# A change to a kernel

A Trainium2 kernel in raw Bass. Each change is traced through the code before it is run; then its result is given, and at the end why.

## The inputs

The reference program's inputs, by name, type and shape:

~~~text
x: float32 [8, 128, 512]
ctx_4096: float32 [8, 128, 512]
mask_BxSxS2_ff1: float32 [8, 128, 128]
g_xattn: float32 [2]
g_ffn: float32 [2]
L0_ffn_w_gate: float32 [1376, 512]
L0_ffn_w_up: float32 [1376, 512]
L0_ffn_w_down: float32 [512, 1376]
L1_xattn_wq: float32 [512, 4096]
L1_xattn_wk: float32 [512, 1024]
L1_xattn_wv: float32 [512, 1024]
L1_xattn_wo: float32 [4096, 512]
L1_ffn_W_base: float32 [512, 512]
L1_ffn_b_base: float32 [512]
L1_ffn_W_router: float32 [8, 512]
L1_ffn_b_router: float32 [8]
L1_ffn_lora_A: float32 [8, 512, 16]
L1_ffn_lora_B: float32 [8, 16, 512]
~~~

## The kernel

This version passes the check below. Parts that the changes do not touch are left out, as marked.

~~~python
from contextlib import ExitStack
import concourse.bass as bass
from concourse import mybir
from concourse.alu_op_type import AluOpType as ALU
ACT = mybir.ActivationFunctionType
F32 = mybir.dt.float32
F32R = mybir.dt.float32r
BF16 = mybir.dt.bfloat16
FP8 = mybir.dt.float8e4
I32 = mybir.dt.int32
AX_X = mybir.AxisListType.X
P = 128
B = 8
S = 128
T = B * S
D = 512
C = D // P
HQ, G, DH = 32, 8, 128
R = HQ // G
HALF = T // 2
INTER = 1376
IC = -(-INTER // P)
ILAST = INTER - (IC - 1) * P
BLK = 32
E, RANK = 8, 16
EPS = 1e-5
EXP_BITS = 0x7F800000
TINY = 2.0 ** -100
L0_SCALE = float(S) ** -0.5
L1_SCALE = float(DH) ** -0.5
BIG = 1.5e38
def build(nc, x, ctx_in, mask, g_xattn, g_ffn, w_gate, w_up, w_down, wq, wk, wv, wo,
          W_base, b_base, W_router, b_router, lora_A, lora_B, table, out):
    kt_dram = nc.dram_tensor("kt_scratch", (G, DH, T), F32).ap()
    v_dram = nc.dram_tensor("v_scratch", (B, S, G * DH), F32).ap()
    xf = x
    root = ExitStack()
    with root:
        def sem(name):
            return root.enter_context(nc.semaphore(name))
        def alloc(stack, name, shape, dt):
            return stack.enter_context(nc.sbuf_tensor(name, shape, dt))
        def bank(stack, name, shape, dt):
            return stack.enter_context(nc.psum_tensor(name, shape, dt))
# ... lines 45 to 49 left out
        neg_half = alloc(root, "neg_half", [P, 1], F32)
        x_res = alloc(root, "x_res", [P, B, D], F32)
        mask_lim = alloc(root, "mask_lim", [P, B, S], F32)
        xT_hi = alloc(root, "xT_hi", [P, C, T], F32R)
# ... lines 54 to 74 left out
        def load_wq(sp, g, h):
            sp.dma_start(wq_raw[:, h, :, :],
                         wq[:, bass.ds((g * R + h) * DH, DH)].rearrange("(c p) n -> p c n", p=P)).then_inc(s_wqraw[h], 16)
        wo_first = [buf[:, i * D:(i + 1) * D] for buf in (kt_sb[:, 1, :], raw0[:, 3 * T:4 * T]) for i in range(2)]
        s_wofirst = sem("s_wofirst")
        def load_kv_heads(sp, par, g):
            sp.dma_start(kt_sb[:, par, :], kt_dram[bass.ds(g, 1), :, :].rearrange("a p t -> p (a t)")).then_inc(s_kv[par], 16)
            sp.dma_start(v_sb[:, par, :, :], v_dram[:, :, bass.ds(g * DH, DH)].rearrange("b p d -> p b d"))\
              .then_inc(s_kv[par], 16)
# ... lines 84 to 89 left out
        def by_seq(ap):
            return ap.rearrange("p (b s) -> p b s", s=S)
        def over_seqs(tab_ap):
            return tab_ap.unsqueeze(1).broadcast_to([P, B // 2, S])
        def wq_split_hi(act, w, h):
            act.wait_ge(s_wqraw[h], 4 * (w - h) + 16)
            act.activation(wq_hi[:, h, :, :], wq_raw[:, h, :, :], ACT.Copy).then_inc(s_wqhi, 1)
        def wq_split_lo(dve, w, h):
            dve.wait_ge(s_wqhi, w + 1)
            dve.tensor_tensor(wq_lo[:, h, :, :], wq_raw[:, h, :, :], wq_hi[:, h, :, :].bitcast(F32),
                              ALU.subtract).then_inc(s_wqlo, 1)
# ... lines 101 to 135 left out
        def need(eng, s, value):
            if not isinstance(value, int) or value > 0:
                eng.wait_ge(s, value)
        dve_n = [0]
        def mark(ins):
            dve_n[0] += 1
            ins.then_inc(s_dve, 1)
            return dve_n[0]
        def link(dve, ins):
            dve.wait_ge(s_dve, mark(ins))
        def by_chunk(ap):
            return ap.rearrange("p (c s) -> p c s", c=C)
        ln_n = [0, 0, 0]
        ln_slot = [[0, 0], [0, 0]]
        def ln_stats(dve, src, slot=0):
            need(dve, s_rstd, ln_slot[0][slot])
            link(dve, dve.bn_stats(stats[:, slot, :], src))
            link(dve, dve.bn_aggr(mv[:, slot, :], stats[:, slot, :]))
            dve.tensor_scalar(ve[:, slot, 0:1], mv[:, slot, 1:2], EPS, None, ALU.add).then_inc(s_var, 1)
            dve.tensor_scalar(ve[:, slot, 1:2], mv[:, slot, 0:1], -1.0, None, ALU.mult).then_inc(s_var, 1)
            ln_n[0] += 1
            ln_slot[0][slot] = ln_n[0]
        def ln_root(pool, slot=0):
            need(pool, s_applied, ln_slot[1][slot])
            ln_n[1] += 1
            ln_slot[1][slot] = ln_n[1]
            pool.wait_ge(s_var, 2 * ln_n[1])
            pool.tensor_tensor(rn[:, slot, 0:1], ve[:, slot, 0:1], neg_half[:, :], ALU.pow).then_inc(s_root, 1)
            pool.wait_ge(s_root, ln_n[1])
            pool.tensor_tensor(rn[:, slot, 1:2], ve[:, slot, 1:2], rn[:, slot, 0:1], ALU.mult).then_inc(s_rstd, 1)
        def ln_apply(act, src, dst, slot=0):
            ln_n[2] += 1
            act.wait_ge(s_rstd, ln_n[2])
            act.activation(dst, src, ACT.Identity, bias=rn[:, slot, 1:2], scale=rn[:, slot, 0:1]).then_inc(s_applied, 1)
        with ExitStack() as mid:
            wguT = alloc(mid, "wguT", [P, 2, C, INTER], BF16)
            wdT = alloc(mid, "wdT", [P, IC, D], BF16)
            NBX = D // BLK
            xs = alloc(mid, "xs", [P, 3, NBX], F32)
            x_w = qT[:, 1, 0, :]
            x_8 = qT[:, 1, 1, 0:D // 4].bitcast(FP8)
            x_q = alloc(mid, "x_q", [P, D], BF16)
            s_xsc, s_xw, s_x8 = sem("s_xsc"), sem("s_xw"), sem("s_x8")
            s_xq, s_xqT, s_xqTc = sem("s_xq"), sem("s_xqT"), sem("s_xqTc")
            def to_blocks(ap):
                return ap.rearrange("p (n k) -> p n k", k=BLK)
            def over_block(sc, j, n):
                return sc[:, j, :].unsqueeze(2).broadcast_to([P, n // BLK, BLK])
            def input_norms(b):
                return B + b + 1 + max(b - 4, 0)
            def input_norm(act, b):
                need(act, s_xw, b)
                ln_apply(act, x_res[:, b, :], xn[:, :], 0)
            def input_units(pool, b):
                pool.wait_ge(s_xsc, b + 1)
                need(pool, s_x8, b)
                pool.tensor_tensor(to_blocks(x_w), to_blocks(xn[:, :]), over_block(xs, 2, D), ALU.mult).then_inc(s_xw, 1)
            def input_back(pool, b):
                pool.wait_ge(s_x8, b + 1)
                need(pool, s_xqT, b)
                pool.tensor_tensor(to_blocks(x_q[:, :]), to_blocks(x_8), over_block(xs, 1, D), ALU.mult).then_inc(s_xq, 1)
            def exponent_scale(dve, sc):
                link(dve, dve.tensor_scalar(sc[:, 1, :].bitcast(I32), sc[:, 0, :].bitcast(I32), EXP_BITS, None,
                                            ALU.bitwise_and))
                link(dve, dve.tensor_scalar(sc[:, 1, :], sc[:, 1, :], TINY, 16.0, ALU.max, ALU.mult))
                return dve.reciprocal(sc[:, 2, :], sc[:, 1, :])
            def input_max(dve, b):
                dve.wait_ge(s_applied, input_norms(b))
                need(dve, s_xq, b)
                return mark(dve.tensor_reduce(xs[:, 0, :], to_blocks(xn[:, :]), AX_X, ALU.max, apply_absolute_value=True))
            def input_scale(dve, a):
                dve.wait_ge(s_dve, a)
                exponent_scale(dve, xs).then_inc(s_xsc, 1)
            def input_round(dve, b):
                dve.wait_ge(s_xw, b + 1)
                need(dve, s_xq, b)
                dve.tensor_scalar(x_8, x_w, 7.5 / 64, -7.5 / 64, ALU.min, ALU.max,
                                  saturate=False).then_inc(s_x8, 1)
            with ExitStack() as st:
                ctx_sb = raw0[:, :].rearrange("p (b d) -> p b d", b=B)
                kv_raw = raw1[:, :].rearrange("p (j c n) -> p j c n", j=2, c=C)
                kv_hi = split0[:, :, :].rearrange("p j (c n) -> p j c n", c=C)
                kv_lo = split1[:, :, :].rearrange("p j (c n) -> p j c n", c=C)
                xb_hi = alloc(st, "xb_hi", [P, C, P], F32R)
                xb_lo = alloc(st, "xb_lo", [P, C, P], F32R)
                sim_p = alloc(st, "sim_p", [P, P], F32)
                sim_n = alloc(st, "sim_n", [P, P], F32)
                sm = alloc(st, "sm", [P, 4], F32)
                k_swap, k_t1, k_t2 = r_swap, r_cos, r_sin
                k_rot = alloc(st, "k_rot", [P, HALF], F32)
                v_out = alloc(st, "v_out", [P, 512], F32)
                WQ = INTER
                w_raw = raw2
                w_u = alloc(st, "w_u", [P, 2, WQ], F32)
                w_m = alloc(st, "w_m", [P, WQ], F32)
                w_q = alloc(st, "w_q", [P, 2, WQ], BF16)
                NB = INTER // BLK
                w_amax = alloc(st, "w_amax", [P, NB], F32)
                w_s = alloc(st, "w_s", [P, 3, NB], F32)
                w_rs = alloc(st, "w_rs", [P, 3, NB], F32)
                bk = bank(st, "a_bk", [P, 512], F32)
                bv = bank(st, "a_bv", [P, 512], F32)
                bt = bank(st, "a_bt", [P, 512], F32)
                bs = bank(st, "a_bs", [P, 512], F32)
                bo = bank(st, "a_bo", [P, 512], F32)
                bw = [bank(st, f"a_bw{i}", [P, 1024], BF16) for i in range(2)]
                bc = bank(st, "a_bc", [P, 512], F32)
                b_ctx = [bc, bk, bv, bo]
                b_k = [bk, bc]
                def b_v(u):
                    return bt if u > UNITS // 2 and u % 2 else bv
                s_kvraw = [sem("s_kraw"), sem("s_vraw")]
                s_khi, s_vhi, s_klo, s_vlo = sem("s_khi"), sem("s_vhi"), sem("s_klo"), sem("s_vlo")
                s_ctT, s_cthi, s_ctlo = sem("s_ctT"), sem("s_cthi"), sem("s_ctlo")
                s_kmm, s_kswap, s_kt1, s_kt2, s_krot = (sem(n) for n in ("s_kmm", "s_kswap", "s_kt1", "s_kt2", "s_krot"))
                s_vmm, s_vev = sem("s_vmm"), sem("s_vev")
                s_kst, s_vst = sem("s_kst"), sem("s_vst")
                s_xT, s_xhi, s_xlo = (sem(n) for n in ("s_xT", "s_xhi", "s_xlo"))
                s_sim, s_max, s_exp, s_pn, s_av, s_res = (sem(n) for n in ("s_sim", "s_max", "s_exp", "s_pn", "s_av", "s_res"))
                s_wraw = [sem(f"s_wraw{i}") for i in range(3)]
                s_wsc, s_wu, s_wr, s_wq, s_wT, s_wTc = (sem(n) for n in ("s_wsc", "s_wu", "s_wr", "s_wq", "s_wT", "s_wTc"))
                blk = st.enter_context(nc.Block())
                NT = IC + C
                UNITS = 16
                KV0 = 2
                STEPS = UNITS + KV0
                W0 = 1
                U_DVE = 11
                T_IN = NT - 1
                K_SPLIT_AT = (2, 4, 6, 8)
                def head_cols(i):
                    return slice(i * P, (i + 1) * P)
                def tile_rows(t):
                    return ILAST if t == IC - 1 else P
                def w_view(buf, t, k=None):
                    n = 2 * D if t < IC else INTER
                    return buf[0:tile_rows(t), 0:n].rearrange("p (n k) -> p n k", k=BLK)
                def blocks_of(t):
                    return (2 * D if t < IC else INTER) // BLK
                def scale_view(s_ap, t):
                    return s_ap[0:tile_rows(t), 0:blocks_of(t)].unsqueeze(2).broadcast_to([tile_rows(t), blocks_of(t), BLK])
                @blk.sync
                def _(sp):
                    sp.dma_start(tab[:, :, :], table.rearrange("p (a n) -> p a n", a=3)).then_inc(s_tab, 16)
                    sp.dma_start(gates[:, 0:2], g_xattn.rearrange("(a n) -> a n", a=1).broadcast_to([P, 2])).then_inc(s_gates, 16)
                    sp.dma_start(gates[:, 2:4], g_ffn.rearrange("(a n) -> a n", a=1).broadcast_to([P, 2])).then_inc(s_gates, 16)
                    def load_w(t):
                        need(sp, s_wu, t - 2)
                        need(sp, s_wsc, t - 2)
                        r = tile_rows(t)
                        if t < IC:
                            for j, w in enumerate((w_gate, w_up)):
                                sp.dma_start(w_raw[0:r, t % 3, j * D:(j + 1) * D], w[t * P:t * P + r, :])\
                                  .then_inc(s_wraw[t % 3], 16)
                        else:
                            m = t - IC
                            for j in range(2):
                                h = INTER // 2
                                sp.dma_start(w_raw[:, t % 3, j * h:(j + 1) * h],
                                             w_down[m * P:(m + 1) * P, j * h:(j + 1) * h]).then_inc(s_wraw[t % 3], 16)
                    def load_kv(c):
                        for j, w in enumerate((wk, wv)):
                            if c:
                                sp.wait_ge(s_klo if j == 0 else s_vlo, C)
                            sp.dma_start(kv_raw[:, j, :, :],
                                         w[:, c * 512:(c + 1) * 512].rearrange("(k p) n -> p k n", p=P)).then_inc(s_kvraw[j], 16)
                    load_w(0)
                    sp.dma_start(x_res[:, 0, :], xf[0]).then_inc(s_x[0], 16)
                    for b in range(2):
                        sp.dma_start(ctx_sb[:, b, :], ctx_in[b]).then_inc(s_ctx[b], 16)
                    load_w(1)
                    load_w(2)
                    for b in range(2, 4):
                        sp.dma_start(ctx_sb[:, b, :], ctx_in[b]).then_inc(s_ctx[b], 16)
                    sp.dma_start(x_res[:, 1, :], xf[1]).then_inc(s_x[1], 16)
                    load_kv(0)
                    for b in range(4, B):
                        sp.dma_start(ctx_sb[:, b, :], ctx_in[b]).then_inc(s_ctx[b], 16)
                    for t in range(STEPS):
                        if W0 <= t and t - W0 + 3 < NT:
                            load_w(t - W0 + 3)
                        if t + 2 < B:
                            sp.dma_start(x_res[:, t + 2, :], xf[t + 2]).then_inc(s_x[t + 2], 16)
                        if t == 1:
                            for b in range(B):
                                sp.dma_start(mask_lim[:, b, :], mask[b]).then_inc(s_mask, 16)
                        if t == 2:
                            load_kv(1)
                        u = t - KV0
                        if 0 <= u < UNITS:
                            sp.wait_ge(s_krot, u + 1)
                            g, half = 4 * (u // 8) + (u % 8) // 2, u % 2
                            sp.dma_start(kt_dram[g, :, half * HALF:(half + 1) * HALF], k_rot[:, :]).then_inc(s_kst, 16)
                            sp.wait_ge(s_vev, u + 1)
                            sp.dma_start(v_dram[u % 8, :, (u // 8) * 512:(u // 8 + 1) * 512], v_out[:, :]).then_inc(s_vst, 16)
                    sp.wait_ge(s_kst, 16 * UNITS)
                    sp.wait_ge(s_vst, 16 * UNITS)
                @blk.gpsimd
                def _(pool):
                    pool.memset(neg_half[:, :], -0.5).then_inc(s_const, 1)
                    pool.wait_ge(s_const, 1)
                    def to_units(t):
                        pool.wait_ge(s_wsc, t + 1)
                        need(pool, s_wq, t - 1)
                        pool.tensor_tensor(w_view(w_u[:, t % 2, :], t), w_view(w_raw[:, t % 3, :], t),
                                           scale_view(w_rs[:, t % 3, :], t), ALU.mult).then_inc(s_wu, 1)
                    def split_v_lo(c):
                        for k in range(C // 2, C):
                            pool.wait_ge(s_vhi, C * c + k + 1)
                            pool.tensor_tensor(kv_lo[:, 1, k, :], kv_raw[:, 1, k, :], kv_hi[:, 1, k, :].bitcast(F32),
                                               ALU.subtract).then_inc(s_vlo, 1)
                    to_units(0)
                    for t in range(STEPS):
                        if t < B:
                            ln_root(pool)
                        if t in (T_IN, T_IN + 1):
                            ln_root(pool, 0)
                        if t == T_IN + 1:
                            input_units(pool, 0)
                            input_back(pool, 0)
                        w = t - W0
                        if 0 < w + 1 < NT:
                            to_units(w + 1)
                        u = t - KV0
                        if t == 1:
                            split_v_lo(0)
                        if 0 <= u < UNITS:
                            pool.wait_ge(s_kswap, u + 1)
                            need(pool, s_krot, u)
                            pool.tensor_tensor(by_seq(k_t2[:, :]), by_seq(k_swap[:, :]), over_seqs(sin_t), ALU.mult).then_inc(s_kt2, 1)
                            pool.wait_ge(s_kt2, u + 1)
                            pool.wait_ge(s_kt1, u + 1)
                            if u < U_DVE:
                                need(pool, s_kst, 16 * u)
                                pool.tensor_tensor(k_rot[:, :], k_t1[:, :], k_t2[:, :], ALU.add).then_inc(s_krot, 1)
                            if u == 7:
                                split_v_lo(1)
                        if 0 <= w < NT:
                            pool.wait_ge(s_wr, w + 1)
                            pool.tensor_tensor(w_view(w_q[:, w % 2, :], w), w_view(w_q[:, w % 2, :], w),
                                               scale_view(w_s[:, w % 3, :], w), ALU.mult).then_inc(s_wq, 1)
                @blk.scalar
                def _(act):
                    act.wait_ge(s_gates, 32)
                    act.activation(tg[:, :], gates[:, :], ACT.Tanh).then_inc(s_tg, 1)
                    act.wait_ge(s_tab, 16)
                    act.activation(ident16[:, :], ident, ACT.Copy).then_inc(s_tg, 1)
                    def split_k(c):
                        act.wait_ge(s_kvraw[0], 16)
                        for k in range(C):
                            act.activation(kv_hi[:, 0, k, :], kv_raw[:, 0, k, :], ACT.Copy).then_inc(s_khi, 1)
                    def split_v(c):
                        act.wait_ge(s_kvraw[1], 16 * (c + 1))
                        need(act, s_vmm, 8 * c)
                        for k in range(C):
                            act.activation(kv_hi[:, 1, k, :], kv_raw[:, 1, k, :], ACT.Copy).then_inc(s_vhi, 1)
                    def k_head(i):
                        act.wait_ge(s_kvraw[0], 32)
                        act.wait_ge(s_kmm, 2 * i + 2)
                        act.activation(kv_hi[:, 0, :, head_cols(i)], kv_raw[:, 0, :, head_cols(i)], ACT.Copy).then_inc(s_khi, 1)
                    def split_ctx(b):
                        act.wait_ge(s_ctT, b + 1)
                        act.activation(xT_hi[:, :, b * P:(b + 1) * P], by_chunk(b_ctx[b % 4][:, :]), ACT.Copy).then_inc(s_cthi, 1)
                    for t in range(STEPS):
                        if t < 2:
                            for b in range(4 * t, 4 * t + 4):
                                split_ctx(b)
                        if t < B:
                            need(act, s_xT, t)
                            ln_apply(act, x_res[:, t, :], xn[:, :])
                        if t == 1:
                            split_k(0)
                            split_v(0)
                        if 0 <= t - 1 < B:
                            b = t - 1
                            act.wait_ge(s_xT, b + 1)
                            need(act, s_sim, b)
                            act.activation(xb_hi[:, :, :], by_chunk(bt[:, :]), ACT.Copy).then_inc(s_xhi, 1)
                        if 0 <= t - 2 < B:
                            b = t - 2
                            act.wait_ge(s_max, b + 1)
                            act.activation(sim_p[:, :], bs[:, 0:P], ACT.Exp, bias=sm[:, 1:2], scale=L0_SCALE,
                                           accum_out=sm[:, 2:3]).then_inc(s_exp, 1)
                        u = t - KV0
                        w = t - W0 - 2
                        if 0 <= w < NT:
                            r = tile_rows(w)
                            act.wait_ge(s_wT, w + 1)
                            if w < IC:
                                act.activation(wguT[:, :, :, w * P:w * P + r],
                                               bw[0][:, :].rearrange("p (j c i) -> p j c i", j=2, c=C)[:, :, :, 0:r],
                                               ACT.Copy).then_inc(s_wTc, 1)
                            else:
                                m = w - IC
                                act.activation(wdT[:, 0:8, m * P:(m + 1) * P],
                                               bw[0][:, :].rearrange("p (c i) -> p c i", c=8), ACT.Copy)
                                act.activation(wdT[:, 8:10, m * P:(m + 1) * P],
                                               bw[1][:, 0:256].rearrange("p (c i) -> p c i", c=2), ACT.Copy)
                                act.activation(wdT[0:ILAST, 10, m * P:(m + 1) * P], bw[1][0:ILAST, 256:384],
                                               ACT.Copy).then_inc(s_wTc, 1)
                        if t == T_IN:
                            input_norm(act, 0)
                        if u in K_SPLIT_AT:
                            k_head(K_SPLIT_AT.index(u))
                        if 0 <= u < UNITS:
                            act.wait_ge(s_kmm, u + 1)
                            need(act, s_kt2, u)
                            act.activation(k_swap[0:64, :], b_k[u % 2][64:128, :], ACT.Copy)
                            act.activation(k_swap[64:128, :], b_k[u % 2][0:64, :], ACT.Copy).then_inc(s_kswap, 1)
                            act.wait_ge(s_vmm, u + 1)
                            need(act, s_vst, 16 * u)
                            act.activation(v_out[:, :], b_v(u)[:, :], ACT.Copy).then_inc(s_vev, 1)
                            if u == 7:
                                split_v(1)
                        if t == T_IN + 1:
                            input_norm(act, 1)
                @blk.vector
                def _(dve):
                    def split_k_lo(c):
                        for k in range(C):
                            dve.wait_ge(s_khi, k + 1)
                            dve.tensor_tensor(kv_lo[:, 0, k, :], kv_raw[:, 0, k, :], kv_hi[:, 0, k, :].bitcast(F32),
                                              ALU.subtract).then_inc(s_klo, 1)
                    def k_head_lo(i):
                        dve.wait_ge(s_khi, C + i + 1)
                        dve.tensor_tensor(kv_lo[:, 0, :, head_cols(i)], kv_raw[:, 0, :, head_cols(i)],
                                          kv_hi[:, 0, :, head_cols(i)].bitcast(F32), ALU.subtract).then_inc(s_klo, 1)
                    def split_v_lo(c):
                        for k in range(C // 2):
                            dve.wait_ge(s_vhi, C * c + k + 1)
                            dve.tensor_tensor(kv_lo[:, 1, k, :], kv_raw[:, 1, k, :], kv_hi[:, 1, k, :].bitcast(F32),
                                              ALU.subtract).then_inc(s_vlo, 1)
                    def split_ctx_lo(b):
                        dve.wait_ge(s_cthi, b + 1)
                        toks = slice(b * P, (b + 1) * P)
                        dve.tensor_tensor(xT_lo[:, :, toks], by_chunk(b_ctx[b % 4][:, :]), xT_hi[:, :, toks].bitcast(F32),
                                          ALU.subtract).then_inc(s_ctlo, 1)
                    amax_at = [0]
                    def block_max(t):
                        r, n = tile_rows(t), blocks_of(t)
                        dve.wait_ge(s_wraw[t % 3], 32 * (t // 3 + 1))
                        need(dve, s_wsc, t)
                        amax_at[0] = mark(dve.tensor_reduce(w_amax[0:r, 0:n], w_view(w_raw[:, t % 3, :], t), AX_X, ALU.max,
                                                            apply_absolute_value=True))
                    def exponents(t):
                        r, n = tile_rows(t), blocks_of(t)
                        dve.wait_ge(s_dve, amax_at[0])
                        need(dve, s_wq, t - 2)
                        return mark(dve.tensor_scalar(w_s[0:r, t % 3, 0:n].bitcast(I32), w_amax[0:r, 0:n].bitcast(I32),
                                                      EXP_BITS, None, ALU.bitwise_and))
                    def scale(t, at):
                        e = w_s[0:tile_rows(t), t % 3, 0:blocks_of(t)]
                        dve.wait_ge(s_dve, at)
                        return mark(dve.tensor_scalar(e, e, TINY, 0.25, ALU.max, ALU.mult))
                    def inverse_scale(t, at):
                        r, n = tile_rows(t), blocks_of(t)
                        dve.wait_ge(s_dve, at)
                        dve.reciprocal(w_rs[0:r, t % 3, 0:n], w_s[0:r, t % 3, 0:n]).then_inc(s_wsc, 1)
                    def weights(t):
                        r, n = tile_rows(t), blocks_of(t) * BLK
                        u, m = w_u[0:r, t % 2, 0:n], w_m[0:r, 0:n]
                        dve.wait_ge(s_wu, t + 1)
                        need(dve, s_dve, rounded_at[0])
                        a = mark(dve.tensor_scalar(m.bitcast(I32), u.bitcast(I32), EXP_BITS, None, ALU.bitwise_and))
                        if t + 2 < NT:
                            block_max(t + 2)
                        dve.wait_ge(s_dve, a)
                        a = mark(dve.tensor_scalar(m, m, 1.0, 1.5 * 2.0 ** 22, ALU.max, ALU.mult))
                        return a
                    def weights_add(t, a):
                        r, n = tile_rows(t), blocks_of(t) * BLK
                        u, m = w_u[0:r, t % 2, 0:n], w_m[0:r, 0:n]
                        dve.wait_ge(s_dve, a)
                        return mark(dve.tensor_tensor(u, u, m, ALU.add))
                    def weights_sub(t, a):
                        r, n = tile_rows(t), blocks_of(t) * BLK
                        u, m = w_u[0:r, t % 2, 0:n], w_m[0:r, 0:n]
                        dve.wait_ge(s_dve, a)
                        need(dve, s_wT, t - 1)
                        rounded_at[0] = mark(dve.tensor_tensor(w_q[0:r, t % 2, 0:n], u, m, ALU.subtract))
                        return rounded_at[0]
                    def weights_clip(t, a):
                        r, n = tile_rows(t), blocks_of(t) * BLK
                        u = w_q[0:r, t % 2, 0:n]
                        dve.wait_ge(s_dve, a)
                        dve.tensor_scalar(u, u, 6.0, -6.0, ALU.min, ALU.max).then_inc(s_wr, 1)
                    rounded_at = [0]
                    for t in (0, 1):
                        block_max(t)
                        inverse_scale(t, scale(t, exponents(t)))
                    for t in range(STEPS):
                        b2, b3, u, w = t - 2, t - 3, t - KV0, t - W0
                        if t == T_IN:
                            ln_stats(dve, x_res[:, 0, :], 0)
                        if t == T_IN + 1:
                            input_scale(dve, input_max(dve, 0))
                            ln_stats(dve, x_res[:, 1, :], 0)
                            input_round(dve, 0)
                        if t < B:
                            dve.wait_ge(s_x[t], 16)
                            ln_stats(dve, x_res[:, t, :])
                        if 0 <= w < NT:
                            a = weights(w)
                        if 0 <= b2 < B:
                            dve.wait_ge(s_sim, b2 + 1)
                            c = mark(dve.tensor_reduce(sm[:, 0:1], bs[:, 0:P], AX_X, ALU.max))
                        if 0 <= w < NT:
                            a = weights_add(w, a)
                        if 0 <= b2 < B:
                            dve.wait_ge(s_dve, c)
                            dve.tensor_scalar(sm[:, 1:2], sm[:, 0:1], -L0_SCALE, None, ALU.mult).then_inc(s_max, 1)
                        if 0 <= w < NT - 2:
                            e = exponents(w + 2)
                        if 0 <= b3 < B:
                            dve.wait_ge(s_av, b3 + 1)
                            dve.wait_ge(s_tg, 1)
                            dve.scalar_tensor_tensor(x_res[:, b3, :], bo[:, :], tg[:, 0:1], x_res[:, b3, :],
                                                     ALU.mult, ALU.add).then_inc(s_res, 1)
                        if 0 <= w < NT:
                            a = weights_sub(w, a)
                        if 0 <= w < NT - 2:
                            e = scale(w + 2, e)
                        if 0 <= b2 < B:
                            dve.wait_ge(s_exp, b2 + 1)
                            c = mark(dve.reciprocal(sm[:, 3:4], sm[:, 2:3]))
                        if 0 <= w < NT:
                            weights_clip(w, a)
                        if 0 <= b2 < B:
                            dve.wait_ge(s_dve, c)
                            need(dve, s_av, b2)
                            dve.tensor_scalar(sim_n[:, :], sim_p[:, :], sm[:, 3:4], None, ALU.mult).then_inc(s_pn, 1)
                        if 0 <= w < NT - 2:
                            inverse_scale(w + 2, e)
                        if t < 2:
                            for b in range(4 * t, 4 * t + 4):
                                split_ctx_lo(b)
                        if t == 1:
                            split_k_lo(0)
                            split_v_lo(0)
                        if 0 <= t - 1 < B:
                            dve.wait_ge(s_xhi, t)
                            dve.tensor_tensor(xb_lo[:, :, :], by_chunk(bt[:, :]), xb_hi[:, :, :].bitcast(F32),
                                              ALU.subtract).then_inc(s_xlo, 1)
                        if 0 <= u < UNITS:
                            dve.wait_ge(s_kswap, u + 1)
                            need(dve, s_krot, u)
                            dve.tensor_tensor(by_seq(k_t1[:, :]), by_seq(b_k[u % 2][:, :]), over_seqs(cos_t), ALU.mult).then_inc(s_kt1, 1)
                            if u >= U_DVE:
                                dve.wait_ge(s_kt1, u + 1)
                                dve.wait_ge(s_kt2, u + 1)
                                dve.wait_ge(s_kst, 16 * u)
                                dve.tensor_tensor(k_rot[:, :], k_t1[:, :], k_t2[:, :], ALU.add).then_inc(s_krot, 1)
                            if u == 7:
                                split_v_lo(1)
                        if u in K_SPLIT_AT:
                            k_head_lo(K_SPLIT_AT.index(u))
                        if t == 3:
                            dve.wait_ge(s_mask, 16 * B)
                            link(dve, dve.tensor_scalar(mask_lim[:, :, :], mask_lim[:, :, :], 0.0, None, ALU.not_equal))
                            dve.tensor_scalar(mask_lim[:, :, :], mask_lim[:, :, :], 0.5, 2.0 * BIG, ALU.subtract, ALU.mult)
                @blk.tensor
                def _(pe):
                    pe.wait_ge(s_tab, 16)
                    for t in range(STEPS):
                        u, b1, b2 = t - KV0, t - 1, t - 2
                        if t < 2:
                            for b in range(4 * t, 4 * t + 4):
                                pe.wait_ge(s_ctx[b], 16)
                                need(pe, s_ctlo, b - 3)
                                for c in range(C):
                                    last = pe.transpose(b_ctx[b % 4][:, c * P:(c + 1) * P], ctx_sb[:, b, c * P:(c + 1) * P], ident)
                                last.then_inc(s_ctT, 1)
                        if 0 <= b1 < B:
                            pe.wait_ge(s_applied, b1 + 1)
                            need(pe, s_xlo, b1)
                            for c in range(C):
                                last = pe.transpose(bt[:, c * P:(c + 1) * P], xn[:, c * P:(c + 1) * P], ident)
                            last.then_inc(s_xT, 1)
                        if 0 <= u < UNITS:
                            u8, c8 = u % 8, u // 8
                            pe.wait_ge(s_klo, C if c8 == 0 else C + u8 // 2 + 1)
                            pe.wait_ge(s_ctlo, B)
                            need(pe, s_kt1, u - 1)
                            cols = slice((u8 // 2) * P, (u8 // 2 + 1) * P)
                            toks = slice((u8 % 2) * HALF, (u8 % 2 + 1) * HALF)
                            for c in range(C):
                                last = product3(pe, b_k[u % 2][:, :], (kv_hi[:, 0, c, cols], kv_lo[:, 0, c, cols]),
                                                (xT_hi[:, c, toks], xT_lo[:, c, toks]), c == 0, c == C - 1)
                            last.then_inc(s_kmm, 1)
                        if 0 <= b2 < B:
                            pe.wait_ge(s_pn, b2 + 1)
                            need(pe, s_res, b2)
                            pe.matmul(bo[:, :], sim_n[:, :], ctx_sb[:, b2, :], start=True, stop=True).then_inc(s_av, 1)
                        if 0 <= u < UNITS:
                            pe.wait_ge(s_vlo, C * (c8 + 1))
                            need(pe, s_vev, u if u <= UNITS // 2 + 1 else u - 1)
                            toks = slice(u8 * P, (u8 + 1) * P)
                            for c in range(C):
                                last = product3(pe, b_v(u)[:, :], (xT_hi[:, c, toks], xT_lo[:, c, toks]),
                                                (kv_hi[:, 1, c, :], kv_lo[:, 1, c, :]), c == 0, c == C - 1)
                            last.then_inc(s_vmm, 1)
                        if 0 <= b1 < B:
                            pe.wait_ge(s_xlo, b1 + 1)
                            pe.wait_ge(s_ctlo, b1 + 1)
                            need(pe, s_exp, b1)
                            toks = slice(b1 * P, (b1 + 1) * P)
                            for c in range(C):
                                last = product3(pe, bs[:, 0:P], (xb_hi[:, c, :], xb_lo[:, c, :]),
                                                (xT_hi[:, c, toks], xT_lo[:, c, toks]), c == 0, c == C - 1)
                            last.then_inc(s_sim, 1)
                        w = t - W0 - 1
                        if 0 <= w < NT:
                            r = tile_rows(w)
                            pe.wait_ge(s_wq, w + 1)
                            pe.wait_ge(s_tg, 2)
                            need(pe, s_wTc, w)
                            if w < IC:
                                for j in range(2):
                                    for c in range(C):
                                        o = (j * C + c) * P
                                        last = pe.transpose(bw[0][:, o:o + r], w_q[0:r, w % 2, o:o + P], ident16[0:r, 0:r])
                            else:
                                for i in range(IC):
                                    n = ILAST if i == IC - 1 else P
                                    dst = bw[i // 8][0:n, (i % 8) * P:(i % 8 + 1) * P]
                                    last = pe.transpose(dst, w_q[:, w % 2, i * P:i * P + n], ident16[:, :])
                            last.then_inc(s_wT, 1)
            with ExitStack() as st:
                NBI = INTER // BLK
                xn2 = alloc(st, "xn2", [P, D], F32)
# ... lines 666 to 678 left out
                NTL = [(0, 512), (512, 512), (1024, INTER - 1024)]
# ... lines 680 to 685 left out
                UNITS_AT = {B: (0, 1), B + 1: (2,), B + 2: (3,)}
                def units_at(s):
                    return UNITS_AT.get(s, ())
                def output_norms(b):
                    return B + min(b + 5, B) + b + 1
                @blk.sync
                def _(sp):
                    for h in range(R):
                        load_wq(sp, 0, h)
                    load_kv_heads(sp, 0, 0)
                    for h in range(R):
                        sp.dma_start(wo_first[h], wo[h * DH:(h + 1) * DH, :]).then_inc(s_wofirst, 16)
                    sp.dma_start(wb_raw, W_base.rearrange("(o p) n -> p o n", p=P)).then_inc(s_dw, 16)
                @blk.gpsimd
                def _(pool):
                    def inner_units(b):
                        pool.wait_ge(s_isc, b + 1)
                        need(pool, s_i8, b)
                        pool.tensor_tensor(to_blocks(i_w[:, :]), to_blocks(inter[:, :]), over_block(is_, 2, INTER),
                                           ALU.mult).then_inc(s_iw, 1)
                    def inner_back(b):
                        pool.wait_ge(s_i8, b + 1)
                        need(pool, s_iqT, b)
                        pool.tensor_tensor(to_blocks(i_q[:, :]), to_blocks(i_8[:, :]), over_block(is_, 1, INTER),
                                           ALU.mult).then_inc(s_iq, 1)
                    for s in range(B + 3):
                        for u in units_at(s)[0:1]:
                            sin_part(pool, u)
                        if 1 <= s <= B:
                            inner_back(s - 1)
                        if s + 1 < B:
                            input_units(pool, s + 1)
                            input_back(pool, s + 1)
                        if s + 2 < B:
                            ln_root(pool, 0)
                        if s < B:
                            inner_units(s)
                        for u in units_at(s)[1:]:
                            sin_part(pool, u)
                        if 2 <= s < B + 2:
                            ln_root(pool, 1)
                @blk.vector
                def _(dve):
                    def gate_up(s, i):
                        o, n = NTL[i]
                        q = 3 * s + i
                        dve.wait_ge(s_sil, q + 1)
                        need(dve, s_iw, s)
                        dve.tensor_tensor(inter[:, o:o + n], sil[:, q % 2, 0:n], gu[q % 2][1][:, 0:n], ALU.mult).then_inc(s_mul, 1)
                    def inner_round(b):
                        dve.wait_ge(s_iw, b + 1)
                        need(dve, s_iq, b)
                        dve.tensor_scalar(i_8[:, :], i_w[:, :], 7.5 / 64, -7.5 / 64, ALU.min, ALU.max,
                                          saturate=False).then_inc(s_i8, 1)
                    for s in range(B + 3):
                        for u in units_at(s)[0:1]:
                            cos_part(dve, u, b_u[u])
                        if 1 <= s <= B:
                            inner_round(s - 1)
                        if s + 1 < B:
                            input_scale(dve, input_max(dve, s + 1))
                        if s < B:
                            gate_up(s, 0)
                        if s + 2 < B:
                            ln_stats(dve, x_res[:, s + 2, :], 0)
                        if s < B:
                            gate_up(s, 1)
                        if s + 1 < B:
                            input_round(dve, s + 1)
                        if s < B:
                            gate_up(s, 2)
                            dve.wait_ge(s_mul, 3 * s + 3)
                            need(dve, s_iq, s)
                            link(dve, dve.tensor_reduce(is_[:, 0, :], to_blocks(inter[:, :]), AX_X, ALU.max,
                                                        apply_absolute_value=True))
                            exponent_scale(dve, is_).then_inc(s_isc, 1)
                        if 2 <= s < B + 2:
                            b = s - 2
                            dve.wait_ge(s_dn, b + 1)
                            dve.scalar_tensor_tensor(x_res[:, b, :], bd[:, :], tg[:, 2:3], x_res[:, b, :],
                                                     ALU.mult, ALU.add).then_inc(s_res1, 1)
                            dve.wait_ge(s_res1, b + 1)
                            ln_stats(dve, x_res[:, b, :], 1)
                        if B - R <= s < B:
                            wq_split_lo(dve, s - B + R, s - B + R)
                        for i, u in enumerate(units_at(s)):
                            if i:
                                cos_part(dve, u, b_u[u])
                            rotate(dve, u, 0, u)
                        if s >= 3:
                            b = s - 3
                            dve.wait_ge(s_n2hi, b + 1)
                            toks = slice(b * P, (b + 1) * P)
                            dve.tensor_tensor(xT_lo[:, :, toks], by_chunk(bn2[:, :]), xT_hi[:, :, toks].bitcast(F32),
                                              ALU.subtract).then_inc(s_n2lo, 1)
                @blk.scalar
                def _(act):
                    def x_from_psum(b):
                        act.wait_ge(s_xqT, b + 1)
                        need(act, s_gu, 3 * b)
                        act.activation(x_qT[:, :, :], by_chunk(bxt), ACT.Copy).then_inc(s_xqTc, 1)
                    def silu(s, i):
                        o, n = NTL[i]
                        q = 3 * s + i
                        act.wait_ge(s_gu, q + 1)
                        need(act, s_mul, q - 1)
                        act.activation(sil[:, q % 2, 0:n], gu[q % 2][0][:, 0:n], ACT.Silu).then_inc(s_sil, 1)
                    def inner_from_psum(b):
                        act.wait_ge(s_iqT, b + 1)
                        need(act, s_dn, b - 1)
                        act.activation(i_qT[:, b % 2, 0:8, :], bit[0][:, :].rearrange("p (c s) -> p c s", c=8), ACT.Copy)
                        act.activation(i_qT[:, b % 2, 8:10, :], bit[1][:, 0:256].rearrange("p (c s) -> p c s", c=2),
                                       ACT.Copy)
                        act.activation(i_qT[0:ILAST, b % 2, 10, :], bit[1][0:ILAST, 256:384],
                                       ACT.Copy).then_inc(s_iqTc, 1)
                    x_from_psum(0)
                    for s in range(B + 3):
                        if s < B:
                            silu(s, 0)
                        if s >= 3:
                            need(act, s_n2T, s - 3)
                            ln_apply(act, x_res[:, s - 3, :], xn2[:, :], 1)
                        for u in units_at(s):
                            swap(act, u, b_u[u])
                        if s < B:
                            silu(s, 1)
                            silu(s, 2)
                        if 1 <= s < B:
                            inner_from_psum(s - 1)
                        if s + 2 < B:
                            input_norm(act, s + 2)
                        if s + 1 < B:
                            x_from_psum(s + 1)
                        if B - R <= s < B:
                            wq_split_hi(act, s - B + R, s - B + R)
                        if s >= 3:
                            b = s - 3
                            act.wait_ge(s_n2T, b + 1)
                            act.activation(xT_hi[:, :, b * P:(b + 1) * P], by_chunk(bn2[:, :]), ACT.Copy).then_inc(s_n2hi, 1)
                        if s == B:
                            inner_from_psum(B - 1)
# ... lines 827 to 881 left out
        with ExitStack() as st:
            WIN = 16
            NWIN = G * B // WIN
# ... lines 885 to 905 left out
            ER = E * RANK
            NRT = E + ER
            GRP = B // 2
# ... lines 909 to 935 left out
            NORMS = 3 * B
            blk = st.enter_context(nc.Block())
            LAST = WIN - 1
            def with_scores(j, last):
                return not (last and j > LAST)
            def with_output(j, last):
                return j >= 1 and not (last and j - 1 > LAST)
            def with_projection(j, last):
                return j >= 2 and not (last and j - 2 > LAST)
# ... lines 945 to 963 left out
            J_NORM, J_TRANS, J_BASE = 10, 11, 12
            J_WB, J_ROUTER = 2, 2 + C
            def chunk_at(j, last):
                return j - J_WB if last and 0 <= j - J_WB < C else None
            J_GROUP0, J_GROUP1 = WIN + 1, WIN + 3
            END = J_BASE + B
            def batch_at(j, last, first):
                return j - first if last and 0 <= j - first < B else None
            @blk.sync
            def _(sp):
                def load_wo(slot, g, h):
                    sp.dma_start(wo_raw[:, slot, :], wo[bass.ds((g * R + h) * DH, DH), :]).then_inc(s_woraw[slot], 16)
                def query_weights(g, w0):
                    for h in range(R):
                        sp.wait_ge(s_wqlo, w0 - R + h + 1)
                        load_wq(sp, g, h)
                def output_weights(g, w0, h0):
                    for h in (h0, h0 + 1):
                        need(sp, s_wolo, w0 + h - 1)
                        load_wo(h % 2, g, h)
                sp.dma_start(wr_raw[:, :], W_router).then_inc(s_dr, 16)
                query_weights(1, R)
                for h in range(2):
                    load_wo(h, 1, h)
                for e in range(E):
                    sp.dma_start(ra[:, :, E + e * RANK:E + (e + 1) * RANK],
                                 lora_A[e].rearrange("(c p) r -> p c r", p=P)).then_inc(s_da, 16)
                sp.dma_start(lb[:, :], lora_B.rearrange("e r o -> (e r) o")).then_inc(s_db, 16)
                sp.dma_start(bias_b[:, :], b_base.rearrange("(a n) -> a n", a=1).broadcast_to([P, D])).then_inc(s_dbias, 16)
                sp.dma_start(bias_r[:, :], b_router.rearrange("(a n) -> a n", a=1).broadcast_to([P, E])).then_inc(s_dbias, 16)
                def window(k, last):
                    for j in range(1 if last else 2):
                        g, w = 2 * k + 1 + j, 8 * k + R * (1 + j)
                        sp.wait_ge(s_o, 16 * k + 8 * j + 1)
                        load_kv_heads(sp, (1 + j) % 2, g)
                        if not last:
                            query_weights(g + 1, w + R)
                        output_weights(g, w, 2)
                        if not last:
                            output_weights(g + 1, w + R, 0)
                with sp.Fori(0, NWIN - 1) as k:
                    window(k, False)
                window(NWIN - 1, True)
                for b in range(B):
                    sp.wait_ge(s_yo, b + 1)
                    sp.dma_start(out[b], x_res[:, b, :]).then_inc(s_out, 16)
                sp.wait_ge(s_out, 16 * B)
            @blk.gpsimd
            def _(pool):
                def normalise(n):
                    pool.wait_ge(s_ri, n + 1)
                    need(pool, s_pT, n)
                    pool.tensor_tensor(pn[:, :, :], pr[:, :, :], rinv[:, :].unsqueeze(2).broadcast_to([P, R, S]),
                                       ALU.mult).then_inc(s_nrm, 1)
                def step(k, j, last):
                    n = WIN * k + j
                    if with_scores(j, last):
                        normalise(n)
                    for u, *_u in units(k, j, last):
                        sin_part(pool, u)
                    if last and j == J_NORM:
                        pool.wait_ge(s_dbias, 32)
                        pool.tensor_tensor(bias_b[:, :], bias_b[:, :], tg[:, 3:4].broadcast_to([P, D]),
                                           ALU.mult).then_inc(s_gbias, 1)
                        pool.wait_ge(s_gbias, 1)
                    b = batch_at(j, last, J_TRANS)
                    if b is not None:
                        pool.wait_ge(s_applied, NORMS + b + 1)
                        pool.tensor_tensor(x_res[:, b, :], x_res[:, b, :], bias_b[:, :], ALU.add).then_inc(s_xb, 1)
                    if batch_at(j, last, J_NORM) is not None:
                        ln_root(pool)
                for e in range(E):
                    pool.memset(kvec[:, :, e], float(e + 1))
                pool.memset(going[:, :, 0], 0.0)
                pool.memset(going[:, :, 1:E], 1.0).then_inc(s_kvec, 1)
                def split_first():
                    for h in range(R):
                        pool.wait_ge(s_wohi, h + 1)
                        pool.tensor_tensor(wo_lo[:, 0, h, :], wo_first[h], wo_hi[:, 0, h, :].bitcast(F32), ALU.subtract)\
                            .then_inc(s_wolo, 1)
                run_steps(pool, step, split_first)
            @blk.scalar
            def _(act):
                def wo_split(w, h, par):
                    act.wait_ge(s_woraw[h % 2], 8 * w - 8 * (h % 2) - 16)
                    act.activation(wo_hi[:, par, h, :], wo_raw[:, h % 2, :], ACT.Copy).then_inc(s_wohi, 1)
# ... lines 1050 to 1056 left out
                def back(m):
                    act.wait_ge(s_pT, m + 1)
                    act.activation(pT[:, :, :], by_chunk(b_pt[:, :]), ACT.Copy).then_inc(s_pTc, 1)
                def out_hi(m, par):
                    act.wait_ge(s_oT, m + 1)
                    act.activation(oT_hi[:, par, :, :], by_chunk(b_ot[:, :]), ACT.Copy).then_inc(s_ohi, 1)
                def step(k, j, last):
                    n = WIN * k + j
                    b = batch_at(j, last, J_TRANS)
                    if b is not None:
                        need(act, s_n3T, b)
                        ln_apply(act, x_res[:, b, :], xn[:, :])
                    c = chunk_at(j - 1, last)
                    if c is not None:
# ... lines 1071 to 1110 left out
            def _(dve):
# ... lines 1112 to 1132 left out
                def residual(m, par, b):
                    dve.wait_ge(s_o, m + 1)
                    dve.scalar_tensor_tensor(x_res[:, b, :], b_o[par][:, :], tg[:, 1:2], x_res[:, b, :],
                                             ALU.mult, ALU.add).then_inc(s_acc, 1)
                def step(k, j, last):
# ... lines 1138 to 1172 left out
                    if batch_at(j, last, J_NORM) is not None:
                        dve.wait_ge(s_acc, n - 2 + 3)
                        ln_stats(dve, x_res[:, j - J_NORM, :])
                    if b is not None and j >= WIN + 1:
                        input_lo(b)
# ... lines 1178 to 1188 left out
                def base(b):
                    dve.wait_ge(s_base, b + 1)
                    dve.wait_ge(s_xb, b + 1)
                    dve.scalar_tensor_tensor(x_res[:, b, :], b_y[b][:, :], tg[:, 3:4], x_res[:, b, :], ALU.mult, ALU.add).then_inc(s_y, 1)
                def lora(b):
                    dve.wait_ge(s_lora, b + 1)
                    dve.wait_ge(s_y, b + 1)
                    dve.scalar_tensor_tensor(x_res[:, b, :], b_l[b % 4][:, :], tg[:, 3:4], x_res[:, b, :],
                                             ALU.mult, ALU.add).then_inc(s_yo, 1)
                def sparsemax(g):
                    zl, zs, zc, kz, sup, on, w = (z[:, i] for i in range(7))
                    count, total, inv, tau = (per_tok[:, i, :] for i in range(4))
                    def flat(ap):
                        return ap.rearrange("p b e -> p (b e)")
                    def over_experts(ap):
                        return ap.unsqueeze(2).broadcast_to([P, GRP, E])
# ... lines 1205 to 1364 left out
_INS = ['x', 'ctx_4096', 'mask_BxSxS2_ff1', 'g_xattn', 'g_ffn', 'L0_ffn_w_gate', 'L0_ffn_w_up', 'L0_ffn_w_down',
# ... lines 1366 to 1373 left out
def kernel(**inputs):
# ... lines 1375 to 1384 left out
    for key, a in arrays.items():
        args.append(nc.dram_tensor(key, a.shape, _mybir.dt.from_np(a.dtype), kind="ExternalInput").ap())
    args.append(nc.dram_tensor("out_0_dram", (B, S, D), F32, kind="ExternalOutput").ap())
# ... lines 1388 to 1391 left out
~~~

## The check

Each version is built for the chip and then run in the instruction-level simulator with its race detector on. The run must end, and the outputs must be finite and agree with the reference within bounds. A version can fail by a data race, a semaphore race, a deadlock, NaN or inf, wrong values, a read of memory that it has not written, or a refusal by the build. The simulator fills memory that was never written with NaN and refuses most reads of bytes that still belong to an earlier tile.

## Change 1, to the kernel above

~~~diff
--- before.py
+++ after.py
@@ -261,7 +261,7 @@
                 STEPS = UNITS + KV0
                 W0 = 1
                 U_DVE = 11
-                T_IN = NT - 1
+                T_IN = NT
                 K_SPLIT_AT = (2, 4, 6, 8)
                 def head_cols(i):
                     return slice(i * P, (i + 1) * P)
@@ -348,11 +348,6 @@
                     for t in range(STEPS):
                         if t < B:
                             ln_root(pool)
-                        if t in (T_IN, T_IN + 1):
-                            ln_root(pool, 0)
-                        if t == T_IN + 1:
-                            input_units(pool, 0)
-                            input_back(pool, 0)
                         w = t - W0
                         if 0 < w + 1 < NT:
                             to_units(w + 1)
@@ -374,6 +369,11 @@
                             pool.wait_ge(s_wr, w + 1)
                             pool.tensor_tensor(w_view(w_q[:, w % 2, :], w), w_view(w_q[:, w % 2, :], w),
                                                scale_view(w_s[:, w % 3, :], w), ALU.mult).then_inc(s_wq, 1)
+                        if t in (T_IN, T_IN + 1):
+                            ln_root(pool, 0)
+                        if t == T_IN + 1:
+                            input_units(pool, 0)
+                            input_back(pool, 0)
                 @blk.scalar
                 def _(act):
                     act.wait_ge(s_gates, 32)
~~~

### Trace

1. The hunks.
   - Hunk 1: `T_IN = NT - 1` becomes `T_IN = NT`. It moves blocks on three engines: vector (`ln_stats`, `input_max`, `input_scale`, `input_round`), scalar (`input_norm` 0 and 1) and gpsimd (`ln_root`, `input_units`, `input_back`). Buffers: `stats`, `mv`, `ve`, `rn`, `xn`, `xs`, `x_w`, `x_8`, `x_q`. Semaphores: `s_dve`, `s_var`, `s_root`, `s_rstd`, `s_applied`, `s_xsc`, `s_xw`, `s_x8`, `s_xq`.
   - Hunk 2: removes the two gpsimd blocks from the top of the step.
   - Hunk 3: places the same two blocks at the end of the gpsimd step, after the rotary part and the `w_q` multiply.

2. Constants. `IC` = ceil(1376/128) = 11, `C` = 4, `NT` = 15, `STEPS` = 16 + 2 = 18. `T_IN` goes from 14 to 15. `T_IN + 1` = 16 is below 18, so all moved blocks are still emitted. No shape, allocation or operand changes.

3. Does the normalisation count still line up? Each engine advances its own entry of `ln_n`. For t = 0..7 gpsimd makes 8 `ln_root` calls, scalar 8 `ln_apply`, vector 8 `ln_stats`. The ninth of each is now at t = 15 and the tenth at t = 16. `input_norms(0)` = 8 + 0 + 1 + 0 = 9, which agrees with `s_applied` after the ninth apply. The counts agree.

4. Vector at t = 15: `ln_stats(dve, x_res[:, 0, :], 0)` is at the head of the step. `need(dve, s_rstd, ln_slot[0][slot])` asks for 8, which the first eight roots give. `s_var` then reaches 18. The last residual into `x_res[:, 0, :]` is at t = 3, so the read is only later than before. Nothing blocks the ninth statistics on this side.

5. Gpsimd at t = 15, in program order.
   - `t < B` is false. `w` = 14, so `0 < w + 1 < NT` is 15 < 15, false; there is no `to_units`.
   - `u` = 13: `pool.wait_ge(s_kswap, u + 1)` asks for `s_kswap` >= 14. The `k_t2` multiply, the waits on `s_kt2` and `s_kt1` follow; `u < U_DVE` is false.
   - `w` = 14: `pool.wait_ge(s_wr, 15)`, then the `w_q` multiply.
   - Only then `ln_root(pool, 0)`: waits `s_var` >= 18, increments `s_root`, then `s_rstd` to 9.

6. Scalar at t = 15, in program order.
   - `w` = 12: waits `s_wT` >= 13 and copies the tile.
   - `if t == T_IN: input_norm(act, 0)`: `need(act, s_xw, 0)` emits nothing; `ln_apply` emits `act.wait_ge(s_rstd, 9)`.
   - Only after it comes the `u` = 13 block, whose second copy carries `.then_inc(s_kswap, 1)`, the fourteenth.

7. Question: does that close a cycle? Scalar holds at `s_rstd` >= 9, which only gpsimd's ninth `ln_root` supplies. Gpsimd holds before that root at `s_kswap` >= 14, which only scalar's `u` = 13 copy supplies, behind the hold. `s_kswap` is created inside this block and has one incrementing line, once per `u`; after t = 14 (`u` = 12) it stands at 13. `s_rstd` is incremented in `ln_root` alone among the printed lines, and stands at 8. Both engines issue their queues in order, and a wait stops the instructions behind it: the Trainium skill gives the ScalarE and GpSimdE queues as strict FIFO. No third engine can raise either semaphore, so neither wait is ever met.

8. Did the old placement avoid it? Formerly at t = 14 `ln_root(pool, 0)` stood before the `s_kswap` wait of that step, so it needed only `s_var` from the head of vector's step. The move behind the `u` block is what turns the order round; the new value of `T_IN` alone would leave the root in front.

9. The t = 16 blocks, briefly. Gpsimd's tenth root and `input_units(pool, 0)` come after its `u` = 14 waits, while scalar's `input_norm(act, 1)` stands after scalar's `u` block, so that pair has no such inversion. Vector at t = 16 waits `s_applied` >= 9 in `input_max`, which never arrives, so it stalls too. PE stalls in turn at `s_kt1` and `s_wTc` counts. These are consequences of the same stop.

10. Weighing. Left-out lines do not touch the cycle: `s_kswap` is local, and the index 9 is fixed by printed calls. No race or wrong value is met before it, since the first fourteen steps keep their order, t = 14 only loses the moved blocks, and at t = 15 only `ln_stats` of them runs before the stop (step 4). The forecast is a deadlock between scalar and gpsimd at t = 15, certain on every schedule.

Verdict before the run: it deadlocks (chance of passing: 2 in 100).

### Result

The version deadlocked.

~~~text
DeadlockException: Deadlock detected!
simulate(): machine quiescent with 6 timeline(s) still parked — deadlock:
  Core 0: PL waits for ACT, ACT waits for PL.
  The program has branches, so an instruction said to be still to come may never run.
  Core 0: PL is stuck at I-413 (EventSemaphore, just before kernel.py:360): s_kswap (Sem157) is 13 and must be >= 14. ACT I-679 (Activation, kernel.py:444) would add 1, but comes 3 instructions after I-675, where ACT is stuck; 2 more instructions would add to it.
  Core 0: ACT is stuck at I-675 (Activation, kernel.py:169): s_rstd (Sem139) is 8 and must be >= 9. PL I-423 (TensorTensor, kernel.py:165) would add 1, but comes 6 instructions after I-413, where PL is stuck; 23 more instructions would add to it.
  Core 0: SP is stuck at I-192 (DMACopy, kernel.py:328): s_krot (Sem160) is 13 and must be >= 14. DVE I-1310 (TensorTensor, kernel.py:587) would add 1, but comes 3 instructions after I-1305, where DVE is stuck; 2 more instructions would add to it.
  Core 0: DVE is stuck at I-1305 (EventSemaphore, just before kernel.py:582): s_kswap (Sem157) is 13 and must be >= 14. ACT I-679 (Activation, kernel.py:444) would add 1, but comes 3 instructions after I-675, where ACT is stuck; 2 more instructions would add to it.
  Core 0: PE is stuck at I-2174 (EventSemaphore, just before kernel.py:661): s_wq (Sem180) is 14 and must be >= 15. PL I-418 (TensorTensor, kernel.py:370) would add 1, but comes 3 instructions after I-413, where PL is stuck.
~~~

## Trying a fix

Steps 6 and 7 found this cycle: ACT is held at `s_rstd` 8 of 9, PL at `s_kswap` 13 of 14. The ninth apply must follow scalar's `u` block. Step 9 missed a second cycle: at t = 16 `input_round(dve, 0)` needs `s_xw`, now behind PL's `s_kt1` >= 15 wait; it must follow vector's `u` block.

~~~diff
--- before.py
+++ after.py
@@ -434,6 +434,4 @@
                                 act.activation(wdT[0:ILAST, 10, m * P:(m + 1) * P], bw[1][0:ILAST, 256:384],
                                                ACT.Copy).then_inc(s_wTc, 1)
-                        if t == T_IN:
-                            input_norm(act, 0)
                         if u in K_SPLIT_AT:
                             k_head(K_SPLIT_AT.index(u))
@@ -448,4 +446,6 @@
                             if u == 7:
                                 split_v(1)
+                        if t == T_IN:
+                            input_norm(act, 0)
                         if t == T_IN + 1:
                             input_norm(act, 1)
@@ -531,5 +531,4 @@
                             input_scale(dve, input_max(dve, 0))
                             ln_stats(dve, x_res[:, 1, :], 0)
-                            input_round(dve, 0)
                         if t < B:
                             dve.wait_ge(s_x[t], 16)
@@ -590,4 +589,6 @@
                         if u in K_SPLIT_AT:
                             k_head_lo(K_SPLIT_AT.index(u))
+                        if t == T_IN + 1:
+                            input_round(dve, 0)
                         if t == 3:
                             dve.wait_ge(s_mask, 16 * B)
~~~

Scalar now raises `s_kswap` to 14 before it waits for `s_rstd` >= 9, and vector raises `s_kt1` to 15 before it waits for `s_xw` >= 1. Gpsimd can then reach its roots, `input_units` and `input_back`. The second statistics stay at vector's head, so the tenth root is fed. Counts, operands and space are unchanged, and `xn` is still guarded by `s_xw`. The remaining risk is an ordering that rested on the old positions through left-out aliases, which seems small. Chance of passing: 93 in 100.

The patched version passed the check.

The pass confirms that both waits of the message's cycle, PL's on `s_kswap` and ACT's on `s_rstd`, are met; the patched version was not run on a chip. No run tested the `input_round` hunks alone. The patch cures the fault and keeps the whole change, giving up the early places of the ninth apply and of `input_round`. The cause's two "must follow" are too strong: "`ln_root(pool, 0)`" and "`input_units(pool, 0)`" ahead of gpsimd's `u` block would also serve.

## Why change 1 failed

An increment behind an unmet wait in its own engine's stream never issues; the code and the message show it. Before the change, the root stood ahead of gpsimd's `s_kswap` wait.

The second cycle, read from the code, has the same rule: `input_units` stood ahead of the `s_kt1` wait.

A chip would hang too: the Trainium skill's page on debugging hangs lists unsatisfiable semaphore waits as a cause. The failing version was not run on a chip.

The trace in hindsight. The forecast before the run was right, and by the true cause: steps 5 to 7.

Step 9 is false twice. "Vector at t = 16 waits `s_applied` >= 9": DVE parks earlier, at t = 15, on the `s_kswap` wait of its `u` = 13 block. "PE stalls in turn at `s_kt1` and `s_wTc` counts": it parks at t = 16 on `s_wq`. Its `s_kt1` wait for 13 there is met, and so is its `s_wTc` wait for 13 at t = 15; the next `s_wTc` wait stands behind the `s_wq` wait.

Step 9 also missed the second cycle at t = 16, between vector's `input_round` and gpsimd's `input_units`. It compared gpsimd with scalar alone. No run showed this cycle: the first one stopped the failing version before it, and the patched version moves `input_round` behind vector's `s_kt1` increment. The left-out lines named in step 10 did not matter to the first cycle.

To carry over. When a block holding waits and increments is moved within one engine's step, list the waits it now stands behind, and check whether any engine that supplies them waits, earlier in its own order, on the moved block's increments, directly or through further engines. For a block moved earlier, do the same for the increments that its waits now stand in front of. Do this for each engine and for each step in which the block runs.
